# A change to a kernel

A Trainium2 kernel in raw Bass. Each change is traced through the code before it is run; then its result is given, and at the end why.

## The inputs

From the reference program:

~~~python
kernel_name = 'mk_gnn_ffn_d1_gnn_r8_321a0a'
~~~

The reference program's inputs, by name, type and shape:

~~~text
x: float32 [6250, 512]
src: int32 [106250]
dst: int32 [106250]
L0_gnn_W_self: float32 [512, 512]
L0_gnn_b_self: float32 [512]
L0_gnn_W_neigh: float32 [512, 512]
L0_gnn_gamma: float32 [512]
L0_gnn_beta: float32 [512]
L0_gnn_alpha: float32 []
L0_ffn_gate_weight: float32 [16, 512]
L0_ffn_w1: float32 [16, 256, 512]
L0_ffn_w2: float32 [16, 512, 256]
~~~

## The kernel

This version passes the check below. Parts that the changes do not touch are left out, as marked.

~~~python
import concourse.bass as bass
from concourse import mybir
from contextlib import ExitStack
P = 128
N, D, EXPERTS, FF = 6250, 512, 16, 256
EDGES = 106250
CHUNKS = D // P
TILES = -(-N // P)
TAIL = N - (TILES - 1) * P
HALF = 4
UNROLL = 2 * HALF
ROUNDS = (TILES - 1) // UNROLL
EDGE_TILES = -(-EDGES // P)
EDGE_CHUNKS = -(-EDGE_TILES // P)
STEPS = EDGE_TILES + TILES
SHALF = 8
BODY = 2 * SHALF
STEP_ROUNDS = STEPS // BODY
SLOTS = -(-2 * N // P) + EXPERTS
RING = 3
CAP = (TILES + 1) * P
DUMMY = EXPERTS * CAP
SCALE = 1024.0
TOP = 2.0 ** 13
EPS = 1e-5
CREDIT = UNROLL
assert STEPS % BODY == 0 and TILES == UNROLL * ROUNDS + 1 and SLOTS % RING == 0
def ready(i):
    return CREDIT + i + 1
def reuse(i, ring):
    return CREDIT - ring + i + 1
def masks(q, n):
    return HALF * q + n
class Count:
    def __init__(self, eng, sem, start):
        self.eng, self.sem, self.start, self.n = eng, sem, start, 0
    def link(self, ins):
        ins.then_inc(self.sem, 1)
        self.n += 1
        self.eng.wait_ge(self.sem, self.start + self.n)
class Part:
    def __init__(self, q, par, n=HALF, rows=P):
        self.q, self.par, self.n, self.rows = q, par, n, rows
    def tile(self, b):
        return HALF * self.q + b
def build(nc, x, src, dst, w_self, b_self, w_neigh, gamma, beta, alpha, gate_t, w1_t, w2_t, out):
    f32, f16, bf16, i32 = mybir.dt.float32, mybir.dt.float16, mybir.dt.bfloat16, mybir.dt.int32
    ALU = mybir.AluOpType
    ACT = mybir.ActivationFunctionType
    X = mybir.AxisListType.X
    ds = bass.ds
    ctx = ExitStack()
    with ctx:
        def sem(name):
            return ctx.enter_context(nc.semaphore(name))
        def sems(name, n):
            return [sem(f"{name}{i}") for i in range(n)]
        def sb(name, shape, dt=f32):
            return ctx.enter_context(nc.sbuf_tensor(name, shape, dt))
        table = nc.dram_tensor("table", [N, 2 * D], f16).ap()
        self_d = nc.dram_tensor("self_d", [TILES * P, D], f32).ap()
        resid_d = nc.dram_tensor("resid_d", [TILES * P, D], f32).ap()
        bucket = nc.dram_tensor("bucket", [DUMMY + P, 2 * D], f16).ap()
        w1_parts = nc.dram_tensor("w1_parts", [EXPERTS * P, CHUNKS * 2 * FF], f16).ap()
        agg = sb("agg", [P, TILES, D + 1])
        wparts = sb("wparts", [P, 2, 2, CHUNKS, D], f16)
        wsp, wnp = wparts[:, 0, :, :, :], wparts[:, 1, :, :, :]
        gwp = sb("gwp", [P, 2, CHUNKS, EXPERTS], f16)
        gammab = sb("gammab", [P, D])
        betab = sb("betab", [P, D])
        alphab = sb("alphab", [P, 1])
        minus_alpha = sb("minus_alpha", [P, 1])
        ident = sb("ident", [P, P])
        identh = sb("identh", [P, P], f16)
        identb = sb("identb", [P, P], bf16)
        ones = sb("ones", [P, P])
        before = sb("before", [P, EXPERTS + 1])
        before16 = sb("before16", [P, P], bf16)
        ones16 = sb("ones16", [P, P], bf16)
        onesh = sb("onesh", [P, 1], f16)
        shift = sb("shift", [EXPERTS, EXPERTS + 1])
        iota_row = sb("iota_row", [P, P])
# ... lines 83 to 101 left out
        WORK = 18320
        work = sb("work", [P, WORK])
        place = [0]
        def cut(words, start=None):
            if start is not None:
                place[0] = start
            a = place[0]
            place[0] += words
            assert place[0] <= WORK, place[0]
            return work[:, a:a + words]
        xin = cut(UNROLL * D, 0).rearrange("p (b n) -> p b n", b=UNROLL)
        xs = cut(HALF * D).rearrange("p (b n) -> p b n", b=HALF)
        tb = cut(UNROLL * D).bitcast(f16).rearrange("p (b n) -> p b n", b=UNROLL)
        KW = STEPS + BODY
        idx_all = cut(KW, WORK - 3 * KW).bitcast(i32)
        dstrel = cut(KW)
        jrow = cut(KW).bitcast(i32)
        scratch = agg[:, :, :].rearrange("p t n -> p (t n)")
        b_at = [0]
        def cut_b(words):
            b_at[0] += words
            return scratch[:, b_at[0] - words:b_at[0]]
# ... lines 124 to 130 left out
        turn = cut_b(1)
        kvals = cut_b(STEPS)
        later = cut_b(STEPS)
        jall = cut_b(STEPS)
        tall = cut_b(STEPS)
        hit = cut_b(2 * STEPS).rearrange("p (a k) -> p a k", a=2)
        DIRTY = -(-b_at[0] // (D + 1))
        gath = cut(SHALF * D, 0).bitcast(f16).rearrange("p (b n) -> p b n", b=SHALF)
        hot = cut(BODY * P // 2).bitcast(f16).rearrange("p (h b n) -> p h b n", h=2, b=SHALF)
        idxb = cut(BODY).bitcast(i32)
        cx = cut(D)
        cxp = cut(D).bitcast(f16)
        cxn = cut(D)
        cxt = cut(D).bitcast(f16).rearrange("p (a c n) -> p a c n", a=2, c=CHUNKS)
        cs = cut(D)
        cr = cut(D)
        stage = cut(CHUNKS * FF).rearrange("p (c n) -> p c n", c=CHUNKS)
        staged = cut(CHUNKS * FF).bitcast(f16).rearrange("p (c a n) -> p c a n", c=CHUNKS, a=2)
        wst = cut((2 * D + EXPERTS) * CHUNKS)
        ws, wn, gw = (wst[:, a * CHUNKS:b * CHUNKS].rearrange("p (c n) -> p c n", c=CHUNKS)
                      for a, b in ((0, D), (D, 2 * D), (2 * D, 2 * D + EXPERTS)))
        bself = cut(D)
        assert place[0] <= WORK - 3 * KW
        D_AT = WORK - 11130
        scaled = cut(2 * D, D_AT).rearrange("p (b n) -> p b n", b=2)
        aggt = cut(2 * D).bitcast(f16).rearrange("p (b a c n) -> p b a c n", b=2, a=2, c=CHUNKS)
        sbuf = cut(2 * D).rearrange("p (b n) -> p b n", b=2)
        rbuf = cut(2 * D).rearrange("p (b n) -> p b n", b=2)
        below = cut(2 * D).rearrange("p (b n) -> p b n", b=2)
        x2f = cut(2 * D).rearrange("p (b n) -> p b n", b=2)
        x2 = cut(HALF * D).bitcast(f16).rearrange("p (b n) -> p b n", b=HALF)
        x2t = cut(2 * D).bitcast(f16).rearrange("p (b a c n) -> p b a c n", b=2, a=2, c=CHUNKS)
        GE = HALF * EXPERTS
        def small():
            return cut(GE).rearrange("p (b e) -> p b e", b=HALF)
        logit, cand, logit2, spot, prod, pickf = small(), small(), small(), small(), small(), small()
        lead = cut(HALF)
        row = cut(4 * HALF).bitcast(i32).rearrange("p (h k b) -> p h k b", h=2, k=2)
        rowf = cut(2 * HALF).rearrange("p (k b) -> p k b", k=2)
        mask = cut(GE // 2).bitcast(bf16).rearrange("p (b e) -> p b e", b=HALF)
        run = cut((HALF + 1) * EXPERTS // 2).bitcast(bf16).rearrange("p (b e) -> p b e", b=HALF + 1)
        w1 = cut(CHUNKS * EXPERTS * FF, 0).bitcast(f16).rearrange("p (e c a n) -> p e c a n", e=EXPERTS, c=CHUNKS, a=2)
        W1E = CHUNKS * FF
        EARLY = D_AT // W1E
        hid = cut(RING * FF).rearrange("p (b n) -> p b n", b=RING)
        hotk = cut(RING * EXPERTS).rearrange("p (b n) -> p b n", b=RING)
        hote = cut(SLOTS * EXPERTS // 2).bitcast(f16).rearrange("p (k e) -> p k e", k=SLOTS)
        old = wparts[:, :, :, :, :].rearrange("p w a c n -> p (w a c n)")
        xf = old[:, 0:RING * 2 * D].rearrange("p (b n) -> p b n", b=RING)
# ... lines 180 to 189 left out
        es2, mixt = cut(2 * EXPERTS), cut(P).bitcast(bf16).rearrange("p (b n) -> p b n", b=2)
        yp = cut(D).bitcast(bf16).rearrange("p (a n) -> p a n", a=2)
        ystack, ylow = cut(D // 2).bitcast(bf16), cut(D)
        STACKED = TILES * 8 * EXPERTS
        stack = old[:, 0:STACKED].bitcast(bf16).rearrange("p (t n) -> p t n", t=TILES)
        after = old[:, STACKED:STACKED + 4 * 448].bitcast(f32)
        diag = after[:, 0:512].rearrange("p (c e f) -> p c e f", c=2, e=EXPERTS)
        same = after[:, 512:768].rearrange("p (e f) -> p e f", e=EXPERTS)
        rep = after[0:EXPERTS, 768:896]
        zero = sb("zero", [P, D])
        spare = mixw[0:EXPERTS, 1, :, :].rearrange("p t e -> p (t e)")
        mean, y16 = spare[:, 0:FF], spare[:, FF:FF + D]
        ps = ctx.enter_context(nc.psum_tensor("ps", [P, 8, 512], f32))
        def bank16(b, dt=f16):
            return ps[:, b, :].bitcast(dt)
        s_const, s_zero, s_edge, s_pad = sem("s_const"), sem("s_zero"), sem("s_edge"), sem("s_pad")
        a_x, a_st = sems("a_x", UNROLL), sems("a_st", UNROLL)
        a_stat, a_norm, a_lo = sem("a_stat"), sem("a_norm"), sem("a_lo")
        b_cmp, b_cnt, b_later, b_jb, b_hit, b_acc, b_done = [sem(f"b_{n}") for n in
                                                             ("cmp", "cnt", "later", "jb", "hit", "acc", "done")]
        w_max, w_tr, w_diag, w_bc, w_scale, w_hi, w_lo = [sem(f"w_{n}") for n in
                                                          ("max", "tr", "diag", "bc", "scale", "hi", "lo")]
        v_ld, v_max, v_hi, v_lo, v_st = [sem(f"v_{n}") for n in ("ld", "max", "hi", "lo", "st")]
        c_g = sems("c_g", SHALF)
        c_step, c_sum, c_hot, c_idx = sem("c_step"), sem("c_sum"), sem("c_hot"), sem("c_idx")
        c_x, c_xp, c_xn, c_r, c_t, c_xt, c_mm, c_s, c_rs, c_ss = [sem(f"c_{n}") for n in
                                                                  ("x", "xp", "xn", "r", "t", "xt", "mm", "s", "rs", "ss")]
        d_s, d_r = sems("d_s", 2), sems("d_r", 2)
        d_inv, d_sc, d_t, d_hi, d_lo, d_mm, d_h = [sem(f"d_{n}") for n in ("inv", "sc", "t", "hi", "lo", "mm", "h")]
        d_stat, d_hn, d_gm, d_bt, d_pr, d_lk, d_x1 = [sem(f"d_{n}") for n in ("stat", "hn", "gm", "bt", "pr", "lk", "x1")]
        d_x2, d_x2l, d_t2, d_xt = [sem(f"d_{n}") for n in ("x2", "x2l", "t2", "xt")]
        d_lg, d_mask, d_pos, d_row = [sem(f"d_{n}") for n in ("lg", "mask", "pos", "row")]
        d_sc1, d_sc2 = sems("d_sc1", HALF), sems("d_sc2", HALF)
        e_w1 = sem("e_w1")
        e_cnt, e_n, e_base, e_reach, e_list, e_done, e_fill = [sem(f"e_{n}") for n in
                                                               ("cnt", "n", "base", "reach", "list", "done", "fill")]
        f_x = sems("f_x", RING)
        f_t, f_xt, f_mm, f_hid, f_hot, f_acc, f_end = [sem(f"f_{n}") for n in
                                                      ("t", "xt", "mm", "hid", "hot", "acc", "end")]
        g_w2 = sems("g_w2", 4)
        g_mean, g_tr, g_trs, g_diag, g_y, g_ys, g_rep, g_yst = [sem(f"g_{n}") for n in
                                                               ("mean", "tr", "trs", "diag", "y", "ys", "rep", "yst")]
        g_ex, g_exd, g_soft, g_mixw, g_rt, g_rts, g_o, g_x, g_out = [sem(f"g_{n}") for n in
                                                                     ("ex", "exd", "soft", "mixw", "rt", "rts", "o", "x", "out")]
        v_link, r_link, k_link, p_link, q_link = sem("v_link"), sem("r_link"), sem("k_link"), sem("p_link"), sem("q_link")
        def rounds(eng, body):
            with eng.Fori(0, ROUNDS) as it:
                body(it, UNROLL, P)
            body(ROUNDS, 1, TAIL)
        def halves(it, n, rows):
            return [Part(2 * it + h, h, min(HALF, n - h * HALF), rows) for h in range(-(-n // HALF))]
        LAST = 2 * ROUNDS
        def pipeline(eng, step):
            tail = Part(LAST, 0, 1, TAIL)
            step(Part(0, 0), None, None)
            step(Part(1, 1), Part(0, 0), None)
            with eng.Fori(0, ROUNDS - 1) as it:
                step(Part(2 * it + 2, 0), Part(2 * it + 1, 1), Part(2 * it, 0))
                step(Part(2 * it + 3, 1), Part(2 * it + 2, 0), Part(2 * it + 1, 1))
            step(tail, Part(LAST - 1, 1), Part(LAST - 2, 0))
            step(None, tail, Part(LAST - 1, 1))
            step(None, None, tail)
        def beside(eng, body):
            with eng.Fori(0, EXPERTS) as it:
                body(it, P, "max")
            with eng.Fori(EXPERTS, 2 * EXPERTS) as it:
                body(it, P, "split")
            with eng.Fori(2 * EXPERTS, TILES - 1) as it:
                body(it, P, None)
            body(TILES - 1, TAIL, None)
            with eng.Fori(TILES, STEP_ROUNDS) as it:
                body(it, 0, None)
        def chunks16(a, rows):
            return a.rearrange("p (a c n) -> p a c n", a=2, c=CHUNKS)[:, :, :, 0:rows]
        block = ctx.enter_context(nc.Block())
        @block.sync
        def _(sp):
# ... lines 267 to 278 left out
            def load_x(it, b, rows):
                i = UNROLL * it + b
                sp.wait_ge(a_norm, reuse(i, UNROLL))
                sp.dma_start(xin[0:rows, b, :], x[ds(i * P, rows), :]).then_inc(a_x[b], 16)
            def store_table(it, b, rows):
                i = UNROLL * it + b
                sp.wait_ge(a_lo, ready(i))
                sp.dma_start(table[ds(i * P, rows), :], tb[0:rows, b, :]).then_inc(a_st[b], 16)
            for b in range(UNROLL):
                load_x(0, b, P)
# ... lines 289 to 292 left out
            for b, (to, what) in enumerate(first_use):
                sp.dma_start(to, what).then_inc(a_st[b], 16)
            with sp.Fori(0, ROUNDS - 1) as it:
                for b in range(UNROLL):
                    load_x(it + 1, b, P)
                    store_table(it, b, P)
            load_x(ROUNDS, 0, TAIL)
            for b in range(UNROLL):
                store_table(ROUNDS - 1, b, P)
            store_table(ROUNDS, 0, TAIL)
            sp.dma_start(wn[:, :, :], w_neigh.rearrange("(c p) n -> p c n", p=P)).then_inc(v_st, 16)
            sp.dma_start(ws[:, 0:2, :], w_self[0:2 * P, :].rearrange("(c p) n -> p c n", p=P)).then_inc(c_ss, 16)
            sp.dma_start(ws[:, 2:4, :], w_self[2 * P:, :].rearrange("(c p) n -> p c n", p=P)).then_inc(c_rs, 16)
            for b in range(UNROLL):
                sp.wait_ge(a_st[b], 16 * (1 + ROUNDS + (b == 0)))
            def side(it, rows, w1_turn):
                if w1_turn == "max":
                    sp.wait_ge(v_max, it + 1)
                    sp.dma_start(stage[:, :, :], w1_t[:, ds(it * FF, FF)].rearrange("(c p) n -> p c n", p=P)).then_inc(v_ld, 16)
                elif w1_turn == "split":
                    sp.wait_ge(v_max, EXPERTS + 1)
                    sp.wait_ge(v_lo, it - EXPERTS + 1)
                    sp.dma_start(stage[:, :, :], w1_t[:, ds((it - EXPERTS) * FF, FF)].rearrange("(c p) n -> p c n", p=P)
                                 ).then_inc(v_ld, 16)
                if not rows:
                    return
                i = it
                sp.wait_ge(c_r, i + 1)
                sp.dma_start(cx[0:rows, :], x[ds(i * P, rows), :]).then_inc(c_x, 16)
                sp.wait_ge(c_t, i + 1)
                sp.dma_start(cxp[0:rows, :], table[ds(i * P, rows), :]).then_inc(c_xp, 16)
                sp.wait_ge(c_r, i + 2)
                sp.dma_start(resid_d[ds(i * P, rows), :], cr[0:rows, :]).then_inc(c_rs, 16)
                if w1_turn == "split":
                    sp.wait_ge(v_lo, it - EXPERTS + 2)
                    sp.dma_start(w1_parts[ds((it - EXPERTS) * P, P), :], staged[:, :, :, :].rearrange("p c a n -> p (c a n)")
                                 ).then_inc(v_st, 16)
                sp.wait_ge(c_s, i + 2)
                sp.dma_start(self_d[ds(i * P, rows), :], cs[0:rows, :]).then_inc(c_ss, 16)
# ... lines 332 to 336 left out
            def load_w1(lo, hi):
                for e in range(lo, hi):
                    sp.dma_start(w1[:, e, :, :, :].rearrange("p c a n -> p (c a n)"), w1_parts[e * P:(e + 1) * P, :]).then_inc(e_w1, 16)
            def load_d(nxt, cur, prev):
                if nxt:
                    for b in range(nxt.n):
                        i = nxt.tile(b)
                        sp.wait_ge(d_h, reuse(i, 2))
                        sp.dma_start(sbuf[0:nxt.rows, b % 2, :], self_d[ds(i * P, nxt.rows), :]).then_inc(d_s[b % 2], 16)
                        if cur and b < cur.n:
                            load_r(cur, b)
                    if cur is None and prev is None:
                        load_w1(0, EARLY)
                elif cur:
                    load_r(cur, 0)
            def load_r(part, b):
                i = part.tile(b)
                sp.wait_ge(d_x1, reuse(i, 2))
                sp.dma_start(rbuf[0:part.rows, b % 2, :], resid_d[ds(i * P, part.rows), :]).then_inc(d_r[b % 2], 16)
            def load_step(nxt, cur, prev):
                load_d(nxt, cur, prev)
                if nxt and cur:
                    for b in range(nxt.n, cur.n):
                        load_r(cur, b)
# ... lines 361 to 366 left out
            sp.wait_ge(e_n, 1)
            zeros = zero[:, :].bitcast(f16)
            for e in range(EXPERTS):
                at = sp.value_load(fillrow[0:1, e:e + 1], min_val=e * CAP, max_val=e * CAP + N)
# ... lines 371 to 382 left out
            def store_out(it, n, rows):
                for b in range(n):
                    i = UNROLL * it + b
                    sp.wait_ge(g_x, ready(i))
                    sp.dma_start(out[ds(i * P, rows), :], agg[0:rows, ds(i, 1), 0:D]).then_inc(g_out, 16)
            rounds(sp, store_out)
            sp.wait_ge(g_out, 16 * TILES)
        @block.gpsimd
        def _(pool):
# ... lines 392 to 399 left out
            pool.iota(bounds[:, :], pattern=[[P, TILES - 1]], base=P, channel_multiplier=0, **loose)
            pool.iota(kvals[:, :], pattern=[[1, STEPS]], base=0, channel_multiplier=0, **loose).then_inc(s_const, 1)
            pool.memset(onesh[:, :], 1.0)
            pool.memset(top[:, :, :], 0.0)
# ... lines 404 to 409 left out
            ln.link(pool.affine_select(out=ident[:, :], in_=ones[:, :], compare_op=ALU.is_equal, fill=0.0, base=0,
                                       pattern=[[-1, P]], channel_multiplier=1))
            pool.tensor_copy(identh[:, :], ident[:, :])
            pool.tensor_copy(identb[:, :], ident[:, :])
            pool.affine_select(out=before[:, :], in_=ones[:, 0:EXPERTS + 1], compare_op=ALU.is_gt, fill=0.0, base=0,
                               pattern=[[1, EXPERTS + 1]], channel_multiplier=-1)
            pool.affine_select(out=before16[:, :], in_=ones16[:, :], compare_op=ALU.is_gt, fill=0.0, base=0,
                               pattern=[[1, P]], channel_multiplier=-1)
            pool.affine_select(out=shift[:, :], in_=ones[0:EXPERTS, 0:EXPERTS + 1], compare_op=ALU.is_equal, fill=0.0,
                               base=-1, pattern=[[1, EXPERTS + 1]], channel_multiplier=-1).then_inc(s_const, 1)
            pool.memset(zero[:, :], 0.0)
            pool.memset(agg[:, DIRTY:TILES, :], 0.0).then_inc(s_zero, 1)
            for s in (a_lo, d_gm, d_bt, d_x2l):
                pool.sem_inc(s, CREDIT)
            def low(it, n, rows):
                for b in range(n):
                    i = UNROLL * it + b
                    pool.wait_ge(a_norm, ready(i))
                    pool.tensor_tensor(tb[0:rows, b, D:2 * D], xs[0:rows, b % HALF, :], tb[0:rows, b, 0:D],
                                       ALU.subtract).then_inc(a_lo, 1)
            rounds(pool, low)
            for b in range(UNROLL):
                pool.wait_ge(a_st[b], 16 * (1 + ROUNDS + (b == 0)))
            def gathers(it, rows, w1_turn):
                for s in range(BODY):
                    if s % SHALF == 0:
                        pool.wait_ge(c_idx, 2 * it + s // SHALF + 1)
                    pool.wait_ge(c_step, BODY * it + s + 1 + SHALF)
                    pool.nop(nofuse=True)
                    pool.indirect_dma_start(
                        out=gath[:, s % SHALF, :], out_offset=None, in_=table[:, :],
                        in_offset=bass.IndirectOffsetOnAxis(ap=idxb[:, s:s + 1], axis=0)).then_inc(c_g[s % SHALF], 16)
            with pool.Fori(0, STEP_ROUNDS) as it:
                gathers(it, 0, None)
            share = P // (2 * HALF)
            for n, done in enumerate(d_sc1 + d_sc2):
                pool.dma_start(bucket[DUMMY + n * share:DUMMY + (n + 1) * share, :],
                               zero[n * share:(n + 1) * share, :].bitcast(f16)).then_inc(done, 16)
            def route(nxt, cur, prev):
                if nxt:
                    r = slice(0, nxt.rows)
                    for b in range(nxt.n):
                        i = nxt.tile(b)
                        slot = agg[r, ds(i, 1), 0:D]
                        pool.wait_ge(d_hn, ready(i))
                        pool.nop(nofuse=True)
                        pool.tensor_tensor(slot, slot, gammab[r, :].unsqueeze(1), ALU.mult).then_inc(d_gm, 1)
                    for b in range(nxt.n):
                        i = nxt.tile(b)
                        slot = agg[r, ds(i, 1), 0:D]
                        pool.wait_ge(d_gm, ready(i))
                        pool.nop(nofuse=True)
                        pool.tensor_tensor(slot, slot, betab[r, :].unsqueeze(1), ALU.add).then_inc(d_bt, 1)
                if prev:
                    pool.wait_ge(d_row, prev.q + 1)
                    pool.nop(nofuse=True)
                    for b in range(prev.n):
                        for k, done in ((0, d_sc1), (1, d_sc2)):
                            pool.indirect_dma_start(
                                out=bucket[:, :], in_=x2[0:prev.rows, b, :], in_offset=None,
                                out_offset=bass.IndirectOffsetOnAxis(ap=row[0:prev.rows, prev.par, k, b:b + 1], axis=0),
                            ).then_inc(done[b], 16)
                if cur:
                    for b in range(cur.n):
                        i = cur.tile(b)
                        pool.wait_ge(d_x2, ready(i))
                        pool.tensor_tensor(x2[0:cur.rows, b, D:2 * D], x2f[0:cur.rows, b % 2, :],
                                           x2[0:cur.rows, b, 0:D], ALU.subtract).then_inc(d_x2l, 1)
# ... lines 478 to 483 left out
            lq.link(last)
            pool.tensor_tensor(mixw[:, 0, :, :], mixw[:, 0, :, :], mixw[:, 1, :, :], ALU.add).then_inc(g_mixw, 1)
        @block.scalar
        def _(act):
            for s in (a_norm, d_sc, d_hi, d_hn, d_pr, d_x2, d_xt, g_rts):
                act.sem_inc(s, CREDIT)
            act.sem_inc(c_xt, 1)
            act.sem_inc(f_hid, RING)
            def norm(it, n, rows):
                for part in halves(it, n, rows):
                    act.wait_ge(a_stat, part.q + 1)
                    for m in range(part.n):
                        b = part.par * HALF + m
                        i = part.tile(m)
                        act.wait_ge(a_x[b], 16 * (it + 1))
                        act.wait_ge(a_lo, reuse(i, HALF))
                        act.activation(xs[0:rows, m, :], xin[0:rows, b, :], ACT.Identity,
                                       bias=gb[0:rows, 0, b:b + 1], scale=gs[0:rows, 0, b:b + 1])
                        act.wait_ge(a_st[b], 16 * (it + 1))
                        act.activation(tb[0:rows, b, 0:D], xin[0:rows, b, :], ACT.Identity,
                                       bias=gb[0:rows, 0, b:b + 1], scale=gs[0:rows, 0, b:b + 1]).then_inc(a_norm, 1)
            rounds(act, norm)
            act.wait_ge(b_done, 1)
            def index_copy(it, h):
                q = 2 * it + h
                act.wait_ge(c_step, SHALF * q + SHALF)
                act.nop(nofuse=True)
                act.copy(idxb[:, h * SHALF:(h + 1) * SHALF], idx_all[:, ds(SHALF * q, SHALF)]).then_inc(c_idx, 1)
            def side(it, rows, w1_turn):
                index_copy(it, 0)
                index_copy(it, 1)
                if w1_turn == "split":
                    act.wait_ge(w_scale, 2)
                    act.wait_ge(v_ld, 16 * (it + 1))
                    act.wait_ge(v_st, 16 * (it - EXPERTS + 1))
                    act.activation(staged[:, :, 0, :], stage[:, :, :], ACT.Copy, scale=wscale[:, 3:4]).then_inc(v_hi, 1)
                if not rows:
                    return
                i = it
                act.wait_ge(c_x, 16 * (i + 1))
                act.wait_ge(c_r, i + 1)
                act.nop(nofuse=True)
                act.activation(cxn[0:rows, :], cx[0:rows, :], ACT.Identity, bias=nmr[0:rows, ds(i, 1)],
                               scale=rstd[0:rows, ds(i, 1)]).then_inc(c_xn, 1)
                act.wait_ge(c_t, i + 2)
                act.wait_ge(c_mm, i + 1)
                act.copy(cxt[:, :, :, 0:rows], chunks16(bank16(4), rows)).then_inc(c_xt, 1)
            act.wait_ge(w_scale, 1)
            act.activation(wsp[:, 0, :, :], ws[:, :, :], ACT.Copy, scale=wscale[:, 0:1])
            act.activation(wnp[:, 0, :, :], wn[:, :, :], ACT.Copy, scale=wscale[:, 1:2])
            act.activation(gwp[:, 0, :, :], gw[:, :, :], ACT.Copy, scale=wscale[:, 2:3]).then_inc(w_hi, 1)
            beside(act, side)
            act.wait_ge(d_inv, 1)
            def dense(nxt, cur, prev):
                def scale(b):
                    i, r = nxt.tile(b), slice(0, nxt.rows)
                    act.wait_ge(d_t, reuse(i, 2))
                    act.nop(nofuse=True)
                    act.activation(scaled[r, b % 2, :].unsqueeze(1), agg[r, ds(i, 1), 0:D], ACT.Copy,
                                   scale=inv[r, ds(i, 1)]).then_inc(d_sc, 1)
                def high(b):
                    i = nxt.tile(b)
                    act.wait_ge(d_t, ready(i))
                    act.wait_ge(d_mm, reuse(i, 2))
                    act.copy(aggt[:, b % 2, 0, :, 0:nxt.rows],
                             ps[:, b % 2, :].rearrange("p (c n) -> p c n", c=CHUNKS)[:, :, 0:nxt.rows]).then_inc(d_hi, 1)
                def leaky(b):
                    i, r = cur.tile(b), slice(0, cur.rows)
                    slot = agg[r, ds(i, 1), 0:D]
                    act.wait_ge(d_bt, ready(i))
                    act.wait_ge(d_x1, reuse(i, 2))
                    act.nop(nofuse=True)
                    act.activation(below[r, b % 2, :].unsqueeze(1), slot, ACT.Relu, scale=-1.0).then_inc(d_pr, 1)
# ... lines 557 to 567 left out
                if nxt:
                    act.wait_ge(d_stat, nxt.q + 1)
                    act.nop(nofuse=True)
                    for b in range(nxt.n):
                        i, r, c = nxt.tile(b), slice(0, nxt.rows), b
# ... lines 573 to 575 left out
                if cur:
# ... lines 577 to 580 left out
                    def norm2(b):
                        i, c = cur.tile(b), HALF + b
                        act.wait_ge(d_x2l, reuse(i, 2))
                        act.wait_ge(d_sc1[b], 16 * (cur.q + 1))
                        act.wait_ge(d_sc2[b], 16 * (cur.q + 1))
                        act.nop(nofuse=True)
                        slot = agg[r, ds(i, 1), 0:D]
                        act.activation(x2f[r, b % 2, :].unsqueeze(1), slot, ACT.Identity,
                                       bias=gb[r, 1 - cur.par, c:c + 1], scale=gs[r, 1 - cur.par, c:c + 1])
                        act.activation(x2[r, b, 0:D].unsqueeze(1), slot, ACT.Identity,
                                       bias=gb[r, 1 - cur.par, c:c + 1], scale=gs[r, 1 - cur.par, c:c + 1]).then_inc(d_x2, 1)
                    def move_x2(b):
                        i = cur.tile(b)
                        act.wait_ge(d_t2, ready(i))
                        act.wait_ge(d_lg, reuse(i, 2))
                        act.copy(x2t[:, b % 2, :, :, 0:cur.rows], chunks16(bank16(4 + b % 2), cur.rows)).then_inc(d_xt, 1)
# ... lines 597 to 613 left out
            def mix(it, n, rows):
                for b in range(n):
                    i = UNROLL * it + b
                    act.wait_ge(g_rt, ready(i))
                    act.wait_ge(g_o, reuse(i, 2))
                    act.copy(mixt[:, b % 2, 0:rows], ps[:, 1 + b % 2, 0:rows]).then_inc(g_rts, 1)
            rounds(act, mix)
        @block.tensor
        def _(pe):
            for s in (d_t, d_mm, d_t2, d_lg, g_rt, g_o):
                pe.sem_inc(s, CREDIT)
            pe.sem_inc(c_step, BODY)
            pe.sem_inc(c_t, 1)
            pe.sem_inc(c_mm, 1)
# ... lines 628 to 630 left out
            NJ = TILES - 1
# ... lines 632 to 638 left out
            H = STEPS // 2
# ... lines 640 to 646 left out
                        last = pe.matmul(ps[:, bank + h, 0:H], t[:, c, :], hit[:, c % 2, h * H:(h + 1) * H],
                                         start=c == 0, stop=c == EDGE_CHUNKS - 1)
                last.then_inc(b_acc, 1)
            def powers(n, cols, turns):
                pe.wait_ge(w_max, turns)
                pe.transpose(ps[0:n, 6, 0:P], cols, ident[:, :]).then_inc(w_tr, 1)
                pe.wait_ge(w_diag, turns)
                pe.matmul(ps[:, 6, 256:256 + 2 * n], ones[0:n, :], wpow[0:n, 4:4 + 2 * n], start=True, stop=True).then_inc(w_bc, 1)
            powers(3, wmax[:, 0:3], 1)
            pe.wait_ge(b_done, 1)
            def split_mm(to, left, right, n):
                last = None
                for c in range(n):
                    for a, w in ((0, 0), (0, 1), (1, 0)):
                        last = pe.matmul(to, left(a, c), right(w, c), start=c == 0 and a == 0 and w == 0,
                                         stop=c == n - 1 and a == 1)
                return last
            def step(it, s):
                k = BODY * it + s
                b, h = s % SHALF, s // SHALF
                r = 2 * (s % 2)
                if b == 0:
                    pe.wait_ge(c_hot, 2 * it + h + 1)
                pe.wait_ge(c_g[b], 16 * (2 * it + h + 1))
                pe.wait_ge(c_sum, k + 1)
                oh = hot[:, h, b, :]
                pe.matmul(ps[:, r, :], oh, gath[:, b, 0:D], start=True, stop=False)
                pe.matmul(ps[:, r, :], oh, gath[:, b, D:2 * D], start=False, stop=True)
                pe.matmul(ps[:, r + 1, 0:1], oh, onesh[:, :], start=True, stop=True).then_inc(c_step, 1)
            def side_turn(i, rows):
                pe.wait_ge(c_xp, 16 * (i + 1))
                pe.wait_ge(c_xt, i + 1)
                for k in range(2 * CHUNKS):
                    last = pe.transpose(bank16(4)[:, k * P:k * P + rows], cxp[0:rows, k * P:(k + 1) * P], identh[0:rows, 0:rows])
                last.then_inc(c_t, 1)
            def side_project(i, rows):
                pe.wait_ge(c_xt, i + 2)
                pe.wait_ge(c_s, i + 1)
                split_mm(ps[0:rows, 5, :], lambda a, c: cxt[:, a, c, 0:rows], lambda w, c: wsp[:, w, c, :],
                         CHUNKS).then_inc(c_mm, 1)
            def body(it, rows, w1_turn):
                for s in range(BODY):
                    step(it, s)
                    if rows and s == 5:
                        side_turn(it, rows)
                    if rows and s == 10:
                        side_project(it, rows)
            pe.wait_ge(w_lo, 1)
            with pe.Fori(0, EXPERTS) as it:
                body(it, P, "max")
            powers(1, wmax[:, 2:3], 2)
# ... lines 698 to 703 left out
            def dense(nxt, cur, prev):
                def turn_agg(b):
                    i, r = nxt.tile(b), nxt.rows
                    pe.wait_ge(d_sc, ready(i))
                    pe.wait_ge(d_lo, reuse(i, 2))
                    for c in range(CHUNKS):
                        last = pe.transpose(ps[:, b % 2, c * P:c * P + r], scaled[0:r, b % 2, c * P:(c + 1) * P],
                                            ident[0:r, 0:r])
                    last.then_inc(d_t, 1)
                def project(b):
                    i, r = nxt.tile(b), nxt.rows
                    pe.wait_ge(d_lo, ready(i))
                    pe.wait_ge(d_h, reuse(i, 2))
                    split_mm(ps[0:r, 2 + b % 2, :], lambda a, c: aggt[:, b % 2, a, c, 0:r], lambda w, c: wnp[:, w, c, :],
                             CHUNKS).then_inc(d_mm, 1)
                def turn_x2(b):
                    i, r = cur.tile(b), cur.rows
                    pe.wait_ge(d_x2l, ready(i))
                    pe.wait_ge(d_xt, reuse(i, 2))
                    for k in range(2 * CHUNKS):
                        last = pe.transpose(bank16(4 + b % 2)[:, k * P:k * P + r], x2[0:r, b, k * P:(k + 1) * P],
                                            identh[0:r, 0:r])
                    last.then_inc(d_t2, 1)
                def gate(b):
                    i, r = cur.tile(b), cur.rows
                    pe.wait_ge(d_xt, ready(i))
                    at = (cur.par * HALF + b) * EXPERTS
                    split_mm(ps[0:r, 6, at:at + EXPERTS], lambda a, c: x2t[:, b % 2, a, c, 0:r],
                             lambda w, c: gwp[:, w, c, :], CHUNKS).then_inc(d_lg, 1)
# ... lines 733 to 738 left out
                if prev:
                    pe.wait_ge(d_mask, masks(prev.q, prev.n))
                    n, r = prev.n, prev.rows
                    pe.matmul(ps[0:r, 7, 0:n * EXPERTS], before16[0:r, 0:r], mask[0:r, 0:n, :].rearrange("p b e -> p (b e)"),
                              start=True, stop=False)
                    pe.matmul(ps[0:r, 7, 0:n * EXPERTS], ones16[:, 0:r], run[:, 0:n, :].rearrange("p b e -> p (b e)"),
                              start=False, stop=True).then_inc(d_pos, 1)
                if cur:
                    turn_x2(0)
# ... lines 748 to 763 left out
            def turn(it, b):
                k = RING * it + b
                pe.wait_ge(f_x[b], 16 * (it + 1))
                pe.wait_ge(f_xt, k + 1)
                for j in range(2 * CHUNKS):
                    last = pe.transpose(bank16(b)[:, j * P:(j + 1) * P], xf[:, b, j * P:(j + 1) * P], identh[:, :])
                last.then_inc(f_t, 1)
            def hidden(it, b):
                k = RING * it + b
                e = pe.value_load(expk[0:1, ds(k, 1)], min_val=0, max_val=EXPERTS - 1)
                pe.wait_ge(f_xt, RING + k + 1)
                pe.wait_ge(f_hid, k + 1)
                split_mm(ps[:, 3 + b, 0:FF].unsqueeze(1), lambda a, c: xft[:, b, a, c, :], lambda w, c: w1[:, ds(e, 1), c, w, :],
                         CHUNKS).then_inc(f_mm, 1)
            def collect(it, b):
                k = RING * it + b
                pe.wait_ge(f_hid, RING + k + 1)
                pe.wait_ge(f_hot, k + 1)
                pe.matmul(ps[0:EXPERTS, 6, 0:FF], hotk[:, b, :], hid[:, b, :], start=False, stop=False,
                          skip_group_check=True).then_inc(f_acc, 1)
            pe.matmul(ps[0:EXPERTS, 6, 0:FF], zero[:, 0:EXPERTS], zero[:, 0:FF], start=True, stop=False, skip_group_check=True)
            with pe.Fori(0, SLOTS // RING) as it:
                for b in range(RING):
# ... lines 787 to 793 left out
                collect(it, RING - 1)
            pe.matmul(ps[0:EXPERTS, 6, 0:FF], zero[:, 0:EXPERTS], zero[:, 0:FF], start=False, stop=True,
                      skip_group_check=True).then_inc(f_end, 1)
            pe.wait_ge(g_mean, 1)
# ... lines 798 to 812 left out
            def mix(it, n, rows):
                def turn_weights(b):
                    i = UNROLL * it + b
                    pe.wait_ge(g_rts, reuse(i, 2))
                    pe.matmul(ps[:, 1 + b % 2, 0:rows].unsqueeze(1), stack[0:rows, ds(i, 1), :], identb[0:rows, 0:rows],
                              start=True, stop=True).then_inc(g_rt, 1)
                def combine(b):
                    i = UNROLL * it + b
                    pe.wait_ge(g_rts, ready(i))
                    pe.wait_ge(g_x, reuse(i, 2))
                    pe.matmul(ps[0:rows, 3 + b % 2, :], mixt[:, b % 2, 0:rows], ystack[:, :],
                              start=True, stop=True).then_inc(g_o, 1)
# ... lines 825 to 831 left out
        def _(dve):
# ... lines 833 to 841 left out
            NJ = TILES - 1
# ... lines 843 to 845 left out
            ln.link(dve.tensor_reduce(most[:, :], dstf[:, :, :], X, ALU.max))
            dve.wait_ge(s_const, 1)
            ln.link(dve.tensor_scalar(turn[:, :], iota_p[:, EDGE_CHUNKS - 1:EDGE_CHUNKS], float(EDGE_TILES), 1e6,
                                      ALU.is_ge, ALU.mult))
            ln.link(dve.tensor_tensor(most[:, EDGE_CHUNKS - 1:EDGE_CHUNKS], most[:, EDGE_CHUNKS - 1:EDGE_CHUNKS],
                                      turn[:, :], ALU.add))
            dve.tensor_tensor(passed[:, :, :], bounds[:, :].unsqueeze(1).to_broadcast([P, EDGE_CHUNKS, NJ]),
                              most[:, :].unsqueeze(2).to_broadcast([P, EDGE_CHUNKS, NJ]), ALU.is_gt).then_inc(b_cmp, 1)
            dve.wait_ge(b_cnt, 1)
            ln.link(dve.tensor_tensor(turn[0:NJ, :], ps[0:NJ, 6, 0:1], iota_p[0:NJ, 0:1], ALU.add))
            dve.tensor_scalar(later[0:NJ, :], kvals[0:NJ, :], turn[0:NJ, :], None, ALU.is_gt).then_inc(b_later, 1)
            dve.wait_ge(b_jb, 1)
            H = STEPS // 2
            jsplit = jall[:, :].rearrange("p (h k) -> p h k", h=2)
            ln.link(dve.tensor_copy(jsplit, ps[:, 0:2, 0:H]))
            dve.tensor_copy(jrow[0:1, 0:STEPS], jall[0:1, :])
            ln.link(dve.tensor_tensor(tall[:, :], kvals[:, :], jall[:, :], ALU.subtract))
            for c in range(EDGE_CHUNKS):
                if c >= 2:
                    dve.wait_ge(b_acc, c - 1)
                dve.tensor_scalar(hit[:, c % 2, :], tall[:, :], iota_p[:, c:c + 1], None, ALU.is_equal).then_inc(b_hit, 1)
            dve.wait_ge(b_acc, EDGE_CHUNKS)
            dve.memset(dstrel[:, STEPS:KW], 0.0)
            dve.tensor_copy(idx_all[:, 0:STEPS].rearrange("p (h k) -> p h k", h=2), ps[:, 2:4, 0:H])
            ln.link(dve.scalar_tensor_tensor(dstrel[:, 0:STEPS].rearrange("p (h k) -> p h k", h=2), jsplit, -float(P),
                                             ps[:, 4:6, 0:H], ALU.mult, ALU.add))
            dve.memset(agg[:, 0:DIRTY, :], 0.0).then_inc(b_done, 1)
            count = ln.n
            dve.wait_ge(s_const, 2)
            MAGIC = 0x5f3759df
            CHAIN = 12
            def rstd_chain(ln, cols):
                v, g, f = var[:, 0:cols], guess[:, 0:cols], fix[:, 0:cols]
                ln.link(dve.tensor_scalar(f.bitcast(i32), v.bitcast(i32), 1, None, ALU.logical_shift_right))
                ln.link(dve.tensor_scalar(g.bitcast(i32), f.bitcast(i32), -1.0, float(MAGIC), ALU.mult, ALU.add))
                for _ in range(3):
                    ln.link(dve.tensor_tensor(f, g, g, ALU.mult))
                    ln.link(dve.scalar_tensor_tensor(f, f, -0.5, v, ALU.mult, ALU.mult))
                    ln.link(dve.scalar_tensor_tensor(g, f, 1.5, g, ALU.add, ALU.mult))
            A_LINKS = 2 + 11 + 2
            def norm_a(it, n, rows):
                for part in halves(it, n, rows):
                    ln = Count(dve, v_link, count + part.q * A_LINKS)
                    r, c0 = slice(0, rows), part.par * HALF
                    for m in range(part.n):
                        b = c0 + m
                        dve.wait_ge(a_x[b], 16 * (it + 1))
# ... lines 893 to 902 left out
                    ln.link(dve.scalar_tensor_tensor(nmr[r, at], mv[r, 0:part.n, 0], -1.0, guess[r, 0:part.n], ALU.mult, ALU.mult))
                    dve.wait_ge(a_norm, CREDIT + HALF * part.q - HALF)
                    dve.tensor_scalar(gs[r, 0, c0:c0 + part.n], guess[r, 0:part.n], SCALE, None, ALU.mult)
                    dve.tensor_scalar(gb[r, 0, c0:c0 + part.n], nmr[r, at], SCALE, None, ALU.mult).then_inc(a_stat, 1)
# ... lines 907 to 927 left out
            for b in range(UNROLL):
                dve.wait_ge(a_st[b], 16)
            flat = lambda a: a.rearrange("p c n -> p (c n)")
            dve.tensor_reduce(wmax[:, 0:1], flat(ws[:, :, :]), X, ALU.max, apply_absolute_value=True)
# ... lines 932 to 936 left out
            for k, (raw, parts) in enumerate(((ws, wsp), (wn, wnp), (gw, gwp))):
                last = dve.scalar_tensor_tensor(parts[:, 1, :, :], raw[:, :, :], wscale[:, k:k + 1], parts[:, 0, :, :],
                                                ALU.mult, ALU.subtract)
            last.then_inc(w_lo, 1)
            count += ln.n
            dve.wait_ge(s_zero, 1)
            def one_hots(q, h):
                dve.wait_ge(c_step, SHALF * q + SHALF)
                dve.tensor_tensor(hot[:, h, :, :], iota_row[:, :].unsqueeze(1).to_broadcast([P, SHALF, P]),
                                  dstrel[:, ds(SHALF * q, SHALF)].unsqueeze(2).to_broadcast([P, SHALF, P]),
                                  ALU.is_equal).then_inc(c_hot, 1)
            def add_step(it, s):
                k = BODY * it + s
                j = dve.value_load(jrow[0:1, ds(k, 1)], min_val=0, max_val=TILES - 1)
                dve.wait_ge(c_step, BODY + k + 1)
                dve.wait_ge(c_sum, 2 + k)
                r = 2 * (s % 2)
                dve.tensor_tensor(agg[:, ds(j, 1), :], agg[:, ds(j, 1), :],
                                  ps[:, r:r + 2, :].rearrange("p a n -> p (a n)")[:, 0:D + 1].unsqueeze(1),
                                  ALU.add).then_inc(c_sum, 1)
            def side(it, rows, w1_turn, s):
                if w1_turn == "max" and s == 6:
                    dve.wait_ge(v_ld, 16 * (it + 1))
                    dve.tensor_reduce(wmax[:, ds(it + 3, 1)], flat(stage[:, :, :]), X, ALU.max,
                                      apply_absolute_value=True).then_inc(v_max, 1)
                if w1_turn == "split" and s == 6:
                    dve.wait_ge(v_hi, it - EXPERTS + 1)
                    dve.scalar_tensor_tensor(staged[:, :, 1, :], stage[:, :, :], wscale[:, 3:4], staged[:, :, 0, :],
                                             ALU.mult, ALU.subtract).then_inc(v_lo, 1)
                i = it
                if rows and s == 4:
                    dve.wait_ge(c_xn, i + 1)
                    dve.wait_ge(c_rs, 16 * (i + 1))
                    dve.tensor_tensor(cr[0:rows, :], cx[0:rows, :], cxn[0:rows, :], ALU.add).then_inc(c_r, 1)
                if rows and s == 13:
                    dve.wait_ge(c_mm, i + 2)
                    dve.wait_ge(c_ss, 16 * (i + 1))
                    dve.scalar_tensor_tensor(cs[0:rows, :], ps[0:rows, 5, :], wscale[0:rows, 4:5], bself[0:rows, :],
                                             ALU.mult, ALU.add).then_inc(c_s, 1)
            def body(it, rows, w1_turn):
                one_hots(2 * it + 1, 1)
                for s in range(BODY):
                    add_step(it, s)
                    if s == SHALF - 1:
                        one_hots(2 * it + 2, 0)
                    side(it, rows, w1_turn, s)
# ... lines 983 to 995 left out
            with dve.Fori(TILES, STEP_ROUNDS) as it:
                body(it, 0, None)
            dve.wait_ge(c_sum, 2 + STEPS)
            dve.wait_ge(c_ss, 16 * (TILES + 1))
            dve.wait_ge(c_rs, 16 * (TILES + 1))
# ... lines 1001 to 1006 left out
            CHAIN_LINKS, ROUTE_LINKS = 15, 17
            def dense(nxt, cur, prev):
                def low(b):
                    i, r = nxt.tile(b), nxt.rows
                    dve.wait_ge(d_hi, ready(i))
                    dve.tensor_tensor(aggt[:, b % 2, 1, :, 0:r],
                                      ps[:, b % 2, :].rearrange("p (c n) -> p c n", c=CHUNKS)[:, :, 0:r],
                                      aggt[:, b % 2, 0, :, 0:r], ALU.subtract).then_inc(d_lo, 1)
                def add_self(b):
                    i, r = nxt.tile(b), slice(0, nxt.rows)
                    dve.wait_ge(d_mm, ready(i))
                    dve.wait_ge(d_s[b % 2], 16 * (2 * nxt.q + b // 2 + 1))
                    dve.scalar_tensor_tensor(agg[r, ds(i, 1), 0:D], ps[r, 2 + b % 2, :].unsqueeze(1), wscale[r, 5:6],
                                             sbuf[r, b % 2, :].unsqueeze(1), ALU.mult, ALU.add).then_inc(d_h, 1)
                def stats_h(b):
                    i, r = nxt.tile(b), slice(0, nxt.rows)
                    dve.wait_ge(d_h, ready(i))
                    dve.nop(nofuse=True)
                    return dve.bn_stats(stats[r, b, :], agg[r, ds(i, 1), 0:D])
                def add_residual(b):
                    i, r = cur.tile(b), slice(0, cur.rows)
                    slot = agg[r, ds(i, 1), 0:D]
                    dve.wait_ge(d_pr, ready(i))
                    dve.wait_ge(d_r[b % 2], 16 * (2 * cur.q + b // 2 + 1))
                    part = rbuf[r, b % 2, :]
                    dve.scalar_tensor_tensor(part, below[r, b % 2, :], minus_alpha[r, :], part, ALU.mult, ALU.add).then_inc(d_lk, 1)
                    dve.wait_ge(d_lk, ready(i))
                    dve.scalar_tensor_tensor(slot, slot, 0.0, part.unsqueeze(1), ALU.max, ALU.add).then_inc(d_x1, 1)
                def stats_x1(b):
                    i, r = cur.tile(b), slice(0, cur.rows)
                    dve.wait_ge(d_x1, ready(i))
                    dve.nop(nofuse=True)
                    return dve.bn_stats(stats[r, HALF + b, :], agg[r, ds(i, 1), 0:D])
# ... lines 1040 to 1077 left out
                dve.wait_ge(d_lg, ready(prev.tile(n - 1)))
# ... lines 1079 to 1198 left out
            def mix(it, n, rows):
                for b in range(n):
                    i = UNROLL * it + b
                    slot = agg[0:rows, ds(i, 1), 0:D]
                    dve.wait_ge(g_o, ready(i))
                    dve.tensor_tensor(slot, slot, ps[0:rows, 3 + b % 2, :].unsqueeze(1), ALU.add).then_inc(g_x, 1)
            rounds(dve, mix)
def kernel(x, src, dst, L0_gnn_W_self, L0_gnn_b_self, L0_gnn_W_neigh, L0_gnn_gamma, L0_gnn_beta, L0_gnn_alpha,
# ... lines 1207 to 1219 left out
    arrays = {f"in_{n}": np.ascontiguousarray(a) for n, a in arrays.items()}
    nc = bacc.Bacc("TRN2", target_bir_lowering=False, num_devices=1)
    args = [nc.dram_tensor(n, a.shape, mybir.dt.from_np(a.dtype), kind="ExternalInput").ap() for n, a in arrays.items()]
    args.append(nc.dram_tensor("out_x", (N, D), mybir.dt.float32, kind="ExternalOutput").ap())
# ... lines 1224 to 1227 left out
~~~

## The check

Each version is built for the chip and then run in the instruction-level simulator with its race detector on. The run must end, and the outputs must be finite and agree with the reference within bounds. A version can fail by a data race, a semaphore race, a deadlock, NaN or inf, wrong values, a read of memory that it has not written, or a refusal by the build. The simulator fills memory that was never written with NaN and refuses most reads of bytes that still belong to an earlier tile. The race detector takes semaphore waits and drains, with what follows from them, as order. Queue order serves between TensorE's matmuls and transposes, except in the row-tile case below; on another engine it does not order a compute instruction's write after an earlier compute instruction's read, whatever the distance. It also counts as data races, when nothing orders them, two engines on one PSUM bank and 32-partition quadrant, reads included; two matmuls from different row tiles of one tiling mode into one bank and quadrant; and two Pool instructions in which different Q7 cores both read or both write the same 16 partitions, the cores being counted from each operand's start partition. A wait on an engine's compute instruction covers its earlier compute instructions. Most reads of SBUF or PSUM bytes last written under another tensor's name are refused, padding included.

## Change 1, to the kernel above

~~~diff
--- before.py
+++ after.py
@@ -151,6 +151,8 @@
                       for a, b in ((0, D), (D, 2 * D), (2 * D, 2 * D + EXPERTS)))
         bself = cut(D)
         assert place[0] <= WORK - 3 * KW
+        late = wst[:, 0:SHALF * D].bitcast(f16).rearrange("p (b n) -> p b n", b=SHALF)
+        gathered = [gath[:, b, :] for b in range(SHALF)] + [late[:, b, :] for b in range(SHALF)]
         D_AT = WORK - 11130
         scaled = cut(2 * D, D_AT).rearrange("p (b n) -> p b n", b=2)
         aggt = cut(2 * D).bitcast(f16).rearrange("p (b a c n) -> p b a c n", b=2, a=2, c=CHUNKS)
@@ -210,7 +212,7 @@
         w_max, w_tr, w_diag, w_bc, w_scale, w_hi, w_lo = [sem(f"w_{n}") for n in
                                                           ("max", "tr", "diag", "bc", "scale", "hi", "lo")]
         v_ld, v_max, v_hi, v_lo, v_st = [sem(f"v_{n}") for n in ("ld", "max", "hi", "lo", "st")]
-        c_g = sems("c_g", SHALF)
+        c_g = sems("c_g", BODY)
         c_step, c_sum, c_hot, c_idx = sem("c_step"), sem("c_sum"), sem("c_hot"), sem("c_idx")
         c_x, c_xp, c_xn, c_r, c_t, c_xt, c_mm, c_s, c_rs, c_ss = [sem(f"c_{n}") for n in
                                                                   ("x", "xp", "xn", "r", "t", "xt", "mm", "s", "rs", "ss")]
@@ -430,15 +432,16 @@
             rounds(pool, low)
             for b in range(UNROLL):
                 pool.wait_ge(a_st[b], 16 * (1 + ROUNDS + (b == 0)))
+            pool.wait_ge(w_lo, 1)
             def gathers(it, rows, w1_turn):
                 for s in range(BODY):
                     if s % SHALF == 0:
                         pool.wait_ge(c_idx, 2 * it + s // SHALF + 1)
-                    pool.wait_ge(c_step, BODY * it + s + 1 + SHALF)
+                    pool.wait_ge(c_step, BODY * it + s + 1)
                     pool.nop(nofuse=True)
                     pool.indirect_dma_start(
-                        out=gath[:, s % SHALF, :], out_offset=None, in_=table[:, :],
-                        in_offset=bass.IndirectOffsetOnAxis(ap=idxb[:, s:s + 1], axis=0)).then_inc(c_g[s % SHALF], 16)
+                        out=gathered[s], out_offset=None, in_=table[:, :],
+                        in_offset=bass.IndirectOffsetOnAxis(ap=idxb[:, s:s + 1], axis=0)).then_inc(c_g[s], 16)
             with pool.Fori(0, STEP_ROUNDS) as it:
                 gathers(it, 0, None)
             share = P // (2 * HALF)
@@ -504,20 +507,23 @@
                                        bias=gb[0:rows, 0, b:b + 1], scale=gs[0:rows, 0, b:b + 1]).then_inc(a_norm, 1)
             rounds(act, norm)
             act.wait_ge(b_done, 1)
-            def index_copy(it, h):
-                q = 2 * it + h
-                act.wait_ge(c_step, SHALF * q + SHALF)
+            def next_indices(it, h):
+                q = 2 * (it + 1) + h
+                for s in range(SHALF):
+                    act.wait_ge(c_g[h * SHALF + s], 16 * (it + 1))
                 act.nop(nofuse=True)
+                index_copy(q, h)
+            def index_copy(q, h):
                 act.copy(idxb[:, h * SHALF:(h + 1) * SHALF], idx_all[:, ds(SHALF * q, SHALF)]).then_inc(c_idx, 1)
             def side(it, rows, w1_turn):
-                index_copy(it, 0)
-                index_copy(it, 1)
+                next_indices(it, 0)
                 if w1_turn == "split":
                     act.wait_ge(w_scale, 2)
                     act.wait_ge(v_ld, 16 * (it + 1))
                     act.wait_ge(v_st, 16 * (it - EXPERTS + 1))
                     act.activation(staged[:, :, 0, :], stage[:, :, :], ACT.Copy, scale=wscale[:, 3:4]).then_inc(v_hi, 1)
                 if not rows:
+                    next_indices(it, 1)
                     return
                 i = it
                 act.wait_ge(c_x, 16 * (i + 1))
@@ -528,6 +534,9 @@
                 act.wait_ge(c_t, i + 2)
                 act.wait_ge(c_mm, i + 1)
                 act.copy(cxt[:, :, :, 0:rows], chunks16(bank16(4), rows)).then_inc(c_xt, 1)
+                next_indices(it, 1)
+            index_copy(0, 0)
+            index_copy(1, 1)
             act.wait_ge(w_scale, 1)
             act.activation(wsp[:, 0, :, :], ws[:, :, :], ACT.Copy, scale=wscale[:, 0:1])
             act.activation(wnp[:, 0, :, :], wn[:, :, :], ACT.Copy, scale=wscale[:, 1:2])
@@ -667,11 +676,11 @@
                 r = 2 * (s % 2)
                 if b == 0:
                     pe.wait_ge(c_hot, 2 * it + h + 1)
-                pe.wait_ge(c_g[b], 16 * (2 * it + h + 1))
+                pe.wait_ge(c_g[s], 16 * (it + 1))
                 pe.wait_ge(c_sum, k + 1)
                 oh = hot[:, h, b, :]
-                pe.matmul(ps[:, r, :], oh, gath[:, b, 0:D], start=True, stop=False)
-                pe.matmul(ps[:, r, :], oh, gath[:, b, D:2 * D], start=False, stop=True)
+                pe.matmul(ps[:, r, :], oh, gathered[s][:, 0:D], start=True, stop=False)
+                pe.matmul(ps[:, r, :], oh, gathered[s][:, D:2 * D], start=False, stop=True)
                 pe.matmul(ps[:, r + 1, 0:1], oh, onesh[:, :], start=True, stop=True).then_inc(c_step, 1)
             def side_turn(i, rows):
                 pe.wait_ge(c_xp, 16 * (i + 1))
@@ -866,6 +875,7 @@
                 dve.tensor_scalar(hit[:, c % 2, :], tall[:, :], iota_p[:, c:c + 1], None, ALU.is_equal).then_inc(b_hit, 1)
             dve.wait_ge(b_acc, EDGE_CHUNKS)
             dve.memset(dstrel[:, STEPS:KW], 0.0)
+            dve.memset(idx_all[:, STEPS:KW], 0)
             dve.tensor_copy(idx_all[:, 0:STEPS].rearrange("p (h k) -> p h k", h=2), ps[:, 2:4, 0:H])
             ln.link(dve.scalar_tensor_tensor(dstrel[:, 0:STEPS].rearrange("p (h k) -> p h k", h=2), jsplit, -float(P),
                                              ps[:, 4:6, 0:H], ALU.mult, ALU.add))
~~~

### Trace

1. The diff, hunk by hunk.
 - `late` and `gathered`: new f16 views, `late` over `wst[:, 0:4096]`.
 - `c_g`: 8 semaphores become 16.
 - Pool: new `pool.wait_ge(w_lo, 1)`; the gather waits on `c_step` at `BODY * it + s + 1`, writes `gathered[s]` and increments `c_g[s]`.
 - Scalar: `index_copy` loses its `c_step` wait; `next_indices` waits on `c_g`; two first copies now stand before `act.wait_ge(w_scale, 1)`.
 - Tensor: `step` waits on `c_g[s]` at `16 * (it + 1)` and reads `gathered[s]`.
 - Vector: new `memset` of `idx_all[:, STEPS:KW]`.

2. Sizes. EDGE_TILES is 831, TILES 49, STEPS 880, STEP_ROUNDS 55, KW 896, ROUNDS 6. Words of `work` in the gather phase: `gath` 0–4096, `hot` 4096–5120, `idxb` 5120–5136, `cx` to 5648, `cxp` 6160, `cxn` 6672, `cxt` 7184, `cs` 7696, `cr` 8208, `stage` 9232, `staged` 10256, `wst` 10256–14416, `bself` to 14928. `late` is 10256–14352, exactly `ws` and `wn`; `gw` and `bself` lie outside it. 8 * 512 words as f16 is 8 rows of 1024, the shape of a `gath` slot. No new space is taken, and every view belongs to the one tensor `work`.

3. Does a gather into `late` destroy weights still being read? The Pool waits on `w_lo`, incremented by the last `scalar_tensor_tensor` that reads `raw`. That instruction reads `parts[:, 0]`, written by the three activations ending in `w_hi`; the DVE wait on `w_hi` is in left-out lines, but the passing code needs it for the same data. No printed later line reads `ws` or `wn`. Closed by `pool.wait_ge(w_lo, 1)`.

4. Is a gather slot reused too soon? `c_step` starts at 16. Round 0, s=0 waits for 1, already met. Round 1, s=8 waits for 25, which is step 8 finished, the last reader of that slot. Round 54, s=15 waits for 880, that is 864 steps, so step 863 = 16*53+15 is done. The reader waits `c_g[s]` at 16, 32, ..., 880, one gather per round. Each semaphore has one DMA in flight, so the full-increment rule for DMA semaphores holds.

5. Do dense-phase buffers overwrite `late` while it is read? `sbuf` is 9238–10262, which touches `late`. Vector waits `c_sum` at `2 + STEPS`, and each add waits for its step, so compute after `d_inv` is behind all matmuls. SP's waits before `load_d` are in left-out lines; that same entry loads `w1` over `gath`, which already needs every step to be done.

6. Index counts. `c_idx` is 2 after the first copies; the Pool waits for 1 and 2 in round 0, 3 and 4 in round 1. `next_indices(0, 0)` gives 3 and `next_indices(0, 1)` gives 4. At it=54, q is 110 and 111, columns 880–896; these are never gathered, but are read. The new `memset` writes them as int32 before `b_done`, and the scalar engine waits on `b_done`. The overwrite of an `idxb` half waits for all eight gathers of that half to complete, so the index reads are over. This part holds.

7. Can the new waits form a cycle? In round `it`, `next_indices(it, 0)` needs gathers 0–7 of that round, which need indices already given and steps of round it-1. Then the scalar engine waits `c_t` at i+2, given at PE step 5, and increments `c_xt`, needed at PE step 10, before it calls `next_indices(it, 1)`. Gathers 8–15 need only earlier indices and steps. No cycle shows.

8. Semaphore total: adding up the printed lists with 16 for `c_g` gives about 150, below the 256 on the core, of which some are reserved.

9. Who used the bytes of `idxb` before the first copy? In the first phase `xin` is 0–4096, `xs` 4096–6144, `tb` 6144–10240. So `xs[:, 2, :]` is 5120–5632, and `idxb` at 5120–5136 is its first 16 words. The Pool reads it in `low`: `pool.tensor_tensor(tb[...], xs[0:rows, b % HALF, :], ...)`. The last user of slot 2 is tile 46 (it=5, b=6).

10. Is that Pool read ordered before `index_copy(0, 0)`? The scalar engine's last norm tile is 48, with `act.wait_ge(a_lo, reuse(i, HALF))`: 8 - 4 + 48 + 1 = 53. `low` of tile i brings `a_lo` to 8 + i + 1, so 53 means tile 44. Tiles 45 to 48 are not covered. Its other waits for tile 48: `a_stat` at 13, where DVE itself waited only for `a_norm` 52; `a_x[0]` at 112, which counts the loads of tiles 0, 8, ..., 48; `a_st[0]` at 112, which counts the first-use load and stores of tiles 0, 8, ..., 40. None of them reaches `low` of tile 46, which would need `a_lo` 55.

11. Does `act.wait_ge(b_done, 1)` supply the order? `b_done` is incremented by the `agg[:, 0:DIRTY, :]` memset, before `norm_a` in the DVE program. It says nothing about `a_lo`. After it come `index_copy(0, 0)` and `index_copy(1, 1)` directly, with no other wait; those lines are contiguous.

12. What did the old order rely on? The copies stood in `side`, after `w_scale`. DVE makes the scale from `ws` and `wn`, whose DMAs SP issues after `store_table(ROUNDS, 0, TAIL)`, hence after `a_lo` reached 57. That chain closed the reuse; the moved copies now stand before it. The engines are independent processors, per the Trainium skill's big-picture page, so Pool and Scalar have no order without a semaphore. Words 5120–5128 and 5128–5136 are written on all partitions while the Pool may still read `xs[:, 2, 0:16]` of tile 46.

13. Weighing. Slots, counts, the extra index columns and `late` hold on the printed lines. The one fault is the first `idxb` writes against the Pool's read of `xs` slot 2: an unordered write after read across two engines, independent of the schedule for a detector that works from waits. It would be met at the start of the gather phase, before any wrong output. The forecast is a data race.

Verdict before the run: it fails with a data race (chance of passing: 4 in 100).

### Result

The version failed with a data race.

~~~text
RaceCondition: Single-core race (core 0)
WRITE(work) without proper synchronization with prior op WRITE(work) which is Activation instruction #93, but this WRITE is only synchronized with Activation instructions through #90.
Prior Instruction I-1790 : ACT Activation wait:S[a_lo]>=R[Activation_tmp_1787] out=[dt.float32@work_set+5120:[[18320, 128], [1, 512]]] in=[dt.float32@work_set+3072:[[18320, 128], [1, 512]], dt.float32@gb_set+6:[[16, 128], [1, 1]], dt.float32@gs_set+6:[[16, 128], [1, 1]], 0] func=ActivationFunctionType.Identity 
Current Instruction I-1809 : ACT TensorCopy wait:S[b_done]>=1 out=[dt.int32@work_set+5120:[[18320, 128], [1, 8]]] in=[dt.int32@work_set+15632:[[18320, 128], [1, 8]]]  update:S[c_idx]++1
~~~

## Trying a fix

Steps 9 to 12 found it. The message pairs I-1809 with the scalar engine's own write #93, I-1790, of `xs` slot 2 at word 5120 (tile 46), instead of the Pool read; #90 is tile 44, step 10's limit. An `a_lo` wait at 57 closes both pairs.

~~~diff
--- before.py
+++ after.py
@@ -536,4 +536,5 @@
                 act.copy(cxt[:, :, :, 0:rows], chunks16(bank16(4), rows)).then_inc(c_xt, 1)
                 next_indices(it, 1)
+            act.wait_ge(a_lo, ready(TILES - 1))
             index_copy(0, 0)
             index_copy(1, 1)
~~~

`ready(TILES - 1)` is 57, the final total of `a_lo`: 8 of credit and 49 tiles. Every `low` is then done, and each waited for its `a_norm`, so both the Pool reads and write #93 precede the copies. `low` needs nothing that follows on the scalar engine, so no cycle arises. The remaining risk is a second fault in `late` or the left-out lines; the printed waits around the gathers and index refills hold. Chance of passing: 91 in 100.

The patched version passed the check.

The run confirms that `a_lo` at 57 closes the reported pair; the patched version was not run on a chip. "Steps 9 to 12 found it" is true only of the Pool's read. No run reported that pair, but the wait orders it too. The patch cures the order and keeps the early copies. It gives up their overlap with the last `low` turns: 55, tile 46, would do. Behind `act.wait_ge(w_scale, 1)` is another place.

## Why change 1 failed

The check decides the case: it takes waits and drains, with what follows from them, as order, and on the scalar engine queue order does not order a write after an earlier write. The DVE memset behind `b_done` precedes `norm_a` in program order, so that wait covers no late activation of `norm`.

In the passing kernel the copies stood in `side`, behind `act.wait_ge(w_scale, 1)`. SP issues the weight loads after the last table store. That the scale waits for those loads rests on left-out lines.

On a chip. This kernel was not run on a chip.

The trace in hindsight. Steps 9 to 12 decided it, but they named the Pool's read in `low` as the other access, while the message names the scalar engine's own earlier write of the same words. Step 13's "The one fault" is therefore false: under this check the write-after-write pair also stands. By the printed lines the Pool pair is real in the failing version. The counts 53, 55, 57 and 112 recount correctly. Steps 3 and 5 rested partly on left-out lines, and step 8 on an approximate total. The patched version, which keeps `late` and the new gathers, supports steps 3 to 7 under this check.

To carry over, for the check. When a write into reused scratch moves ahead of a wait, list every earlier user of those words, including writes by the same engine where it is not TensorE, and find a remaining wait or drain that, with what follows from it, covers the last of each.
